# A change to a kernel

A Trainium2 kernel in raw Bass for eight cores. Each change is traced through the code before it is run; then its result is given, and at the end why.

## The inputs

From the reference program:

~~~python
kernel_name = 'mk_macaron_d1_jaxref_1024_391525'
def setup_inputs(seed: int = 0):
    np.random.seed(seed)
    _w = jnp.asarray
    def _L0_attn_setup():
        import jax, jax.numpy as jnp
        import numpy as np
        H = 16
        WIN = 256
        key = jax.random.key(seed)
        k1, k2, k3, k4 = jax.random.split(key, 4)
        B, N, C = (2, 4096, 1024)
        x = jax.random.normal(k1, (B, N, C), dtype=jnp.float32)
        w_qkv = jax.random.normal(k2, (C, 3 * C), dtype=jnp.float32) * 0.02
        w_proj = jax.random.normal(k3, (C, C), dtype=jnp.float32) * 0.02
        b_proj = jax.random.normal(k4, (C,), dtype=jnp.float32) * 0.02
        return {'x': x, 'w_qkv': w_qkv, 'w_proj': w_proj, 'b_proj': b_proj}
    _L0_attn_in = _L0_attn_setup()
    def _L0_ffn_setup():
        import jax, jax.numpy as jnp
        import numpy as np
        B, S, H, E = (4, 2048, 1024, 8)
        key = jax.random.key(seed)
        k1, k2, k3 = jax.random.split(key, 3)
        scale_w = 1.0 / np.sqrt(H)
        return {'x': jax.random.normal(k1, (B, S, H), dtype=jnp.float32), 'router_w': jax.random.normal(k2, (H, E), dtype=jnp.float32) * scale_w, 'router_b': jnp.zeros((E,), dtype=jnp.float32), 'expert_w': jax.random.normal(k3, (E, H, H), dtype=jnp.float32) * scale_w, 'expert_b': jnp.zeros((E, H), dtype=jnp.float32)}
    _L0_ffn_in = _L0_ffn_setup()
    _d = {
        "L0_attn_x": _L0_attn_in["x"],
        "L0_attn_w_qkv": _L0_attn_in["w_qkv"],
        "L0_attn_w_proj": _L0_attn_in["w_proj"],
        "L0_attn_b_proj": _L0_attn_in["b_proj"],
        "L0_ffn_router_w": _L0_ffn_in["router_w"],
        "L0_ffn_router_b": _L0_ffn_in["router_b"],
        "L0_ffn_expert_w": _L0_ffn_in["expert_w"],
        "L0_ffn_expert_b": _L0_ffn_in["expert_b"],
    }
    _x0 = _d["L0_attn_x"]
    _d["L0_attn_x"] = jax.random.normal(jax.random.fold_in(jax.random.key(seed), 1), (32, 2048, 1024), dtype=_x0.dtype)
    del _x0
    return _d
~~~

## The kernel

This version passes the check below. Parts that the changes do not touch are left out, as marked.

~~~python
import numpy as np
import concourse.bass as bass
import concourse.mybir as mybir
from concourse.bass_utils import run_bass_kernel_spmd
F32 = mybir.dt.float32
BF16 = mybir.dt.bfloat16
U32 = mybir.dt.uint32
I32 = mybir.dt.int32
AF = mybir.ActivationFunctionType
ALU = mybir.AluOpType
AX = mybir.AxisListType
B_TOT, S, DM = 32, 2048, 1024
H, DH = 16, 64
NCORE = 8
NSEQ = B_TOT // NCORE
NB = S // 128
NBLK = NSEQ * NB
KC = DM // 128
NE = 8
EPS = 1e-5
NT = NSEQ * S
BAT = 4
NBAT = NBLK // BAT
NPAGE = NBLK + NE - 1
FAR = 1.0e9
LAG = 3
TURN = 2
R_XA = 5
R_XNA = 12
U0, U1 = -20, 4 * NBLK + 28
def chunks_of(b):
    return [c for c in range(3) if 0 <= b % NB + c - 1 < NB]
def fill_units():
    out = []
    for u in range(U0, U1):
        g, j = (u + 12) // 8, (u + 12) % 8
        old = u - TURN
        if 0 <= old < 4 * NBLK:
# ... lines 39 to 41 left out
        for kind, at in (("t2", -17), ("t3", 12)):
# ... lines 43 to 53 left out
        for half, at in ((0, LAG + 4), (1, LAG + 5)):
# ... lines 55 to 57 left out
def by_dve(kind, which):
    return kind in ("proj", "lg", "rk", "t", "t2", "t3")
UNITS = fill_units()
PARTS = {p: i for i, p in enumerate(
    [(27, "P"), (28, "P"), (29, "P"), (29, "Y"), (30, "P"), (32, "P"), (33, "P"), (33, "Y"), (34, "P"), (34, "X"),
     (34, "Y"), (35, "P"), (36, "P"), (37, "P"), (37, "Y"), (38, "P"), (38, "X")])}
UNIT_AT = {(kind, which): i for i, (_, _, kind, which) in enumerate(UNITS)}
BY_ACT = [0]
BY_DVE = [0]
# ... lines 67 to 69 left out
STEP_UNITS = {(u, at): [] for u in range(U0, U1) for at in range(2)}
for _i, _x in enumerate(UNITS):
    STEP_UNITS[_x[0], _x[1]].append(_i)
NUNIT = 3
def unit_bank(i):
    return 5 + i % NUNIT
class Queue:
    def __init__(self, eng):
        self.e = eng
        self.seen = {}
    def wait_ge(self, sem, n):
        if n > self.seen.get(sem.name, 0):
            self.e.wait_ge(sem, n)
            self.seen[sem.name] = n
    def landed(self, sems, i):
        if i >= 0:
            self.wait_ge(sems[i % len(sems)], 16 * (i // len(sems) + 1))
    def landed_upto(self, sems, n):
        for j in range(len(sems)):
            done = len(range(j, n, len(sems)))
            self.wait_ge(sems[j], 16 * done)
class K:
    pass
def unit_done(q, k, kind, which):
    q.wait_ge(k.s_u, UNIT_AT[kind, which] + 1)
def unit_out(q, k, i):
    _, _, kind, which = UNITS[i]
    if by_dve(kind, which):
        q.wait_ge(k.s_ud, BY_DVE[i] + 1)
    else:
        q.wait_ge(k.s_ua, BY_ACT[i] + 1)
def const_layout():
    at, out = 0, {}
    for name, n in (("desc", BAT * NE), ("tri", 72), ("p128", 1), ("evec", NE), ("eps", 1), ("none", NPAGE), ("tok", 2 * NBLK),
                    ("ln2", 1), ("zero", 1)):
        out[name] = (at, at + n)
        at += n
    return out, at
CONST, NCONST = const_layout()
def build_nc():
    nc = bass.Bass("TRN2", target_bir_lowering=False)
    k = K()
    k.x_d = nc.dram_tensor("x", [NT, DM], F32, kind="ExternalInput").ap()
    k.y_d = nc.dram_tensor("y", [NT + 512, DM], F32, kind="ExternalOutput").ap()
    k.wqkv_d = nc.dram_tensor("wqkv", [128, KC, 3 * DM], F32, kind="ExternalInput").ap()
    k.wproj_d = nc.dram_tensor("wproj", [128, KC, DM], F32, kind="ExternalInput").ap()
    k.bproj_d = nc.dram_tensor("bproj", [1, DM], F32, kind="ExternalInput").ap()
    k.rw_d = nc.dram_tensor("rw", [128, KC, NE], F32, kind="ExternalInput").ap()
    k.rb_d = nc.dram_tensor("rb", [1, NE], F32, kind="ExternalInput").ap()
    k.ew_d = nc.dram_tensor("ew", [16, 128, NE, 512], F32, kind="ExternalInput").ap()
    k.eb_d = nc.dram_tensor("eb", [2, NE * 512], F32, kind="ExternalInput").ap()
    k.cf_d = nc.dram_tensor("cf", [128, NCONST], F32, kind="ExternalInput").ap()
    k.cb_d = nc.dram_tensor("cb", [128, 640], BF16, kind="ExternalInput").ap()
    k.xs_d = nc.dram_tensor("xs", [NPAGE * 128, DM], BF16, kind="ExternalOutput").ap()
    k.ys_d = nc.dram_tensor("ys", [NPAGE * 128, DM], BF16, kind="ExternalOutput").ap()
    k.x2_d = nc.dram_tensor("x2", [NT + 512, DM], BF16, kind="ExternalOutput").ap()
    k.meta_d = nc.dram_tensor("meta", [NPAGE * 128, 2], F32, kind="ExternalOutput").ap()
    k.wkc_d = nc.dram_tensor("wkc", [16, 128, NE * 512], BF16, kind="ExternalOutput").ap()
    k.ebc_d = nc.dram_tensor("ebc", [2, 128, NE * 512], BF16, kind="ExternalOutput").ap()
    held = []
    def sb(name, shape, dtype):
        t = nc.sbuf_tensor(name, shape, dtype)
        held.append(t)
        return t.__enter__()
    def drop(n):
        while len(held) > n:
            held.pop().__exit__(None, None, None)
    def sem(name):
        s = nc.semaphore(name)
        held.append(s)
        return s.__enter__()
    def sems(name, n):
        return [sem(f"{name}{i}") for i in range(n)]
    k.cf = sb("cf_sb", [128, NCONST], F32)
    k.cb = sb("cb_sb", [128, 640], BF16)
    k.rw = sb("rw_sb", [128, KC, NE], BF16)
    k.rb = sb("rb_sb", [128, NE], F32)
    k.bproj = sb("bproj_sb", [128, DM], BF16)
    k.slot = sb("slot", [128, 2, NBLK], U32)
    k.gate = sb("gate", [128, 2, NBLK], F32)
    k.tabcol = sb("tabcol", [128, 2], BF16)
# ... lines 151 to 154 left out
    k.inv = sb("inv", [128, 3, 2, 1], F32)
    k.nmi = sb("nmi", [128, 2, 2], F32)
# ... lines 157 to 175 left out
    k.lc = sb("lc", [128, NE], F32)
    k.nxt = sb("nxt", [128, 1], F32)
    k.te = sb("te", [128, NE], F32)
    k.tf = sb("tf", [128, 1], F32)
    k.nmin = sb("nmin", [128, 4, 4], F32)
    k.sums = sb("sums", [128, 4, 4], F32)
    k.rec = sb("rec", [128, 4, 4], F32)
    k.meta = sb("meta_sb", [128, NBLK, 2], F32)
    k.mz = sb("meta_zero", [128, 2 * NPAGE], F32)
    shared = len(held)
    k.wk = [[sb(f"wk{i}", [128, NE * 512], BF16) for i in range(16)], [None] * 16]
    k.eb = [[sb(f"eb{i}_sb", [128, NE * 512], BF16) for i in range(2)], [None] * 2]
    experts = len(held)
    k.xa = sb("xa", [128, R_XA, DM], F32)
    k.xna = sb("xna", [128, R_XNA, DM], BF16)
    k.xnaT = sb("xnaT", [128, 2, KC, 128], BF16)
    drop(experts)
    k.xpg = [sb("xpg", [128, 3, DM], BF16), None]
    k.xsT = [sb("xsT", [128, 2, KC, 128], BF16), None]
    k.yst = sb("yst", [128, 3, DM], BF16)
    drop(shared)
    k.ysg = sb("ysg", [128, 2, DM], BF16)
    k.xb = sb("xb", [128, 2, DM], F32)
    k.xn2 = sb("xn2", [128, 2, DM], BF16)
    k.xnT = sb("xnT", [128, 2, KC, 256], BF16)
    k.wv = sb("wv", [128, KC, DM], BF16)
    k.v = sb("vtok", [128, 8, DM], BF16)
    k.x1 = sb("x1", [128, 8, DM], BF16)
    k.xn3 = sb("xn3", [128, 8, DM], BF16)
    k.kT = sb("kT", [128, KC, 6 * 128], BF16)
    k.qT = sb("qT", [128, KC, 6 * 128], BF16)
    k.p = sb("p", [128, 4, 4 * 384], BF16)
    k.pT = sb("pT", [128, 4, 12, 128], BF16)
    k.wp = sb("wp", [128, KC, DM], BF16)
    k.aT = sb("aT", [128, 2, KC, 128], BF16)
    k.xn3T = sb("xn3T", [128, 2, KC, 128], BF16)
    k.wqk = sb("wqk", [128, KC, 2 * DM], BF16)
    drop(shared)
    for i in range(9):
        k.wk[1][i] = sb(f"wl{i}", [128, NE * 512], BF16)
    k.z = sb("z", [128, 3, DM], F32)
    sb("unused", [128, 2, DM], BF16)
    for i in range(9, 12):
        k.wk[1][i] = sb(f"wl{i}", [128, NE * 512], BF16)
    for i in range(2):
        k.eb[1][i] = sb(f"el{i}_sb", [128, NE * 512], BF16)
    k.x2g = sb("x2g", [128, 4, DM], BF16)
    k.yo = sb("yo", [128, 3, DM], F32)
    k.xsT[1] = sb("xlT", [128, 2, KC, 128], BF16)
    k.xpg[1] = sb("xlg", [128, 3, DM], BF16)
    k.mt = sb("mt", [128, NPAGE, 2], F32)
    k.me = sb("me", [128, NPAGE], F32)
    k.ix = sb("ix", [128, NPAGE], U32)
    sb("unused2", [128, 2048 - 16 * NPAGE], mybir.dt.uint8)
    for i in range(12, 16):
        k.wk[1][i] = sb(f"wl{i}", [128, NE * 512], BF16)
    drop(shared)
    ps = nc.psum_tensor("PS", [128, 4096], F32)
# ... lines 234 to 236 left out
    pt = nc.psum_tensor("PT", [128, 8192], BF16)
    held.append(pt)
    k.pt = pt.__enter__()
    k.s_c = sems("const", 5)
    k.s_eb = sems("expert_bias", 2)
    k.s_wk = sems("expert_w", 16)
    k.s_wl = sem("expert_w_again")
    k.s_el = sem("expert_bias_again")
    k.s_wb = sems("attn_w", 4)
    k.s_xa = sems("xa_in", R_XA)
    k.s_tp = sem("xa_turned")
    k.s_xe = sem("xa_T")
    k.s_sc = [sems("scatterA", R_XNA), sems("scatterC", 8)]
    k.s_xpg = sems("page_in", 3)
    k.s_pgT = sem("page_turned")
    k.s_pge = sem("page_evicted")
    k.s_ys = sems("ys_out", 3)
    k.s_tr = sem("table_turned")
    k.s_tab = sem("table_row")
    k.s_g = sems("ysg_in", 2)
    k.s_xb = sems("xb_in", 2)
    k.s_x2o = sems("x2_out", 8)
    k.s_mz = sem("meta_zero")
    k.s_mzo = sem("meta_cleared")
    k.s_ms = sems("meta_out", 8)
    k.s_mt = sems("meta_in", 3)
    k.s_wc = sem("expert_copy")
    k.s_x2g = sems("x2_gathered", 4)
    k.s_ix = sem("page_tokens")
    k.s_z = sem("x2_with_bias")
    k.s_y = sems("y_out", 3)
    k.s_mv = sems("ln_stats", 3)
    k.s_inv = sems("ln_inv", 3)
    k.s_xn = sems("ln_done", 3)
    k.s_lg = sem("logits")
    k.s_ls = sem("logits_shifted")
# ... lines 273 to 278 left out
    k.s_xl = sem("experts_done")
# ... lines 280 to 299 left out
    return nc
def bank(k, i, off=0, width=512):
    return k.ps[:, 512 * i + off:512 * i + off + width]
def cf(k, name, p=128):
    a, b = CONST[name]
    return k.cf[0:p, a:b]
def logit_cols(m):
    return 512 * (m % 2)
def rank_cols(m):
    return 512 * (2 + m % 2)
GROUPS = [(0, 8), (8, 40), (40, NPAGE)]
class ExpertOffsets:
    def __init__(self, eng):
        self.e = eng
        self.reg = eng.alloc_register("expert")
    def load(self, entry):
        self.e.reg_load(self.reg, entry)
        return self.e.snap(self.reg, min_val=0, max_val=(NE - 1) * 512)
    def give_back(self, v, aps):
        for ap in aps:
            self.e.free_register(bass.RegisterHandle(self.e.lower_ap(ap).regref, self.e.engine))
        self.e.free_register(self.e.lower_val(v * 2))
        self.e.free_register(v.val)
def tensor_program(q, k):
    t = q.e
    def logits(b, src, at):
        for kk in range(KC):
            i = t.matmul(k.ps[:, at:at + NE], src[:, kk, :], k.rw[:, kk, :], start=(kk == 0), stop=(kk == KC - 1))
        return i
    def ranks(m, at):
        q.wait_ge(k.s_oh, m + 1)
        oh = k.oh[:, m % 2, :, :]
        tri, ones = k.cb[:, 0:128], k.cb[:, 128:256]
        for j in range(BAT + 1):
            out = k.ps[:, at + NE * j:at + NE * (j + 1)]
            if j < BAT:
                i = t.matmul(out, tri, oh[:, j, :], start=True, stop=(j == 0))
            for a in range(j):
                i = t.matmul(out, ones, oh[:, a, :], start=(a == 0 and j == BAT), stop=(a == j - 1))
        return i
    def turn_page(n):
        c = n // NPAGE
        q.landed(k.s_xpg, n)
        q.wait_ge(k.s_pge, n - 1)
        for kk in range(KC):
            at = 1024 * (6 + n % 2) + 128 * kk
            m = t.transpose(k.pt[:, at:at + 128], k.xpg[c][:, n % 3, 128 * kk:128 * kk + 128], k.cb[:, 256:384])
        m.then_inc(k.s_pgT, 1)
    offsets = ExpertOffsets(t)
    def experts(c):
        q.wait_ge(k.s_te, c + 1)
        q.wait_ge(k.s_e, 16 * NBLK * c)
        t.matmul(k.ps[0:1, 0:128], k.tabcol[:, c:c + 1], k.cb[:, 256:384], start=True, stop=True).then_inc(k.s_tr, 1)
        q.wait_ge(k.s_tab, c + 1)
        v = offsets.load(k.tabrow[0:1, c, 0:1])
        turn_page(c * NPAGE)
        for i in range(NPAGE):
            n = c * NPAGE + i
            if i + 1 < NPAGE:
                turn_page(n + 1)
            if i == 0:
                for j in range(16 * (c == 0)):
                    q.wait_ge(k.s_wk[j], 16)
                if c:
                    q.wait_ge(k.s_wl, 256)
            q.wait_ge(k.s_pge, n + 1)
            q.wait_ge(k.s_bias, 2 * (n - 3) + 2)
            aps = [k.wk[c][j][:, bass.ds(v, 512)] for j in range(16)]
            ahead = None
            for kk in range(KC):
                for half in range(2):
                    m = t.matmul(bank(k, 2 * (n % 3) + half), k.xsT[c][:, n % 2, kk, :], aps[2 * kk + half],
                                 start=(kk == 0), stop=(kk == KC - 1))
                if kk == 3 and i + 1 < NPAGE:
                    ahead = offsets.load(k.tabrow[0:1, c, i + 1:i + 2])
            m.then_inc(k.s_xl, 1)
            offsets.give_back(v, aps)
            v = ahead
# ... lines 378 to 394 left out
        for at, n, j in runs:
# ... lines 396 to 407 left out
    def unit(i):
        _, _, kind, which = UNITS[i]
# ... lines 410 to 413 left out
        if kind == "t":
# ... lines 415 to 417 left out
            for j in range(n):
                at = 128 * (pair * n + j)
                m = t.transpose(k.pt[:, 1024 * out + 128 * j:1024 * out + 128 * j + 128], k.p[:, old % 4, at:at + 128], ident)
        elif kind == "t2":
            b = which[0]
            q.wait_ge(k.s_xn[1], b + 1)
            for j in range(KC):
                m = t.transpose(k.pt[:, 1024 * out + 128 * j:1024 * out + 128 * j + 128], k.xn2[:, b % 2, 128 * j:128 * j + 128], ident)
        elif kind == "t3":
            b = which[0]
            q.wait_ge(k.s_xn[2], b + 1)
            for j in range(KC):
                m = t.transpose(k.pt[:, 1024 * out + 128 * j:1024 * out + 128 * j + 128], k.xn3[:, b % 8, 128 * j:128 * j + 128], ident)
        elif kind == "lg":
            b = which[0]
            unit_out(q, k, UNIT_AT["t3", (b, 0)])
            m = logits(b, k.xn3T[:, b % 2, :, :], 512 * out)
        elif kind == "rk":
            m = ranks(which[0], 512 * out)
        elif kind == "qk":
            g, j = which
            f0 = 2 * (j // 2) + 8 * (j % 2)
            for blk in (2 * g, 2 * g + 1):
                unit_out(q, k, UNIT_AT["t2", (blk, 0)])
            q.landed(k.s_wb[j % 2:j % 2 + 1], 0)
            for a in range(2):
                for kk in range(KC):
                    m = t.matmul(bank(k, out, 256 * a, 256), k.wqk[:, kk, 128 * (f0 + a):128 * (f0 + a + 1)],
                                 k.xnT[:, g % 2, kk, :], start=(kk == 0), stop=(kk == KC - 1))
        elif kind == "v":
            b, half = which
            q.landed(k.s_wb[2:3], 0)
            for kk in range(KC):
                m = t.matmul(bank(k, out), k.xnT[:, b // 2 % 2, kk, 128 * (b % 2):128 * (b % 2) + 128],
                             k.wv[:, kk, 512 * half:512 * half + 512], start=(kk == 0), stop=(kk == KC - 1))
        else:
            b, half = which
            q.landed(k.s_wb[3:4], 0)
            q.wait_ge(k.s_at, 2 * b + 2)
            for kk in range(KC):
                m = t.matmul(bank(k, out), k.aT[:, b % 2, kk, :], k.wp[:, kk, 512 * half:512 * half + 512],
                             start=(kk == 0), stop=(kk == KC - 1))
        m.then_inc(k.s_u, 1)
    def pv(u):
# ... lines 462 to 477 left out
    def turn_xa(b):
        q.wait_ge(k.s_xn[0], b + 1)
        q.wait_ge(k.s_xe, b - 1)
        for kk in range(KC):
            at = 1024 * (4 + b % 2) + 128 * kk
            m = t.transpose(k.pt[:, at:at + 128], k.xna[:, b % R_XNA, 128 * kk:128 * kk + 128], k.cb[:, 256:384])
        m.then_inc(k.s_tp, 1)
    for b in range(NBLK + 5):
        if b >= 8 and b % 4 == 0:
# ... lines 487 to 491 left out
        if 1 <= b <= NBLK:
            q.wait_ge(k.s_xe, b)
            m, j = (b - 1) // BAT, (b - 1) % BAT
            if j == 0:
# ... lines 496 to 512 left out
def vector_program(q, k):
    v = q.e
    turn = [0]
    def stats(which, n, src, u=None):
        j = turn[0] = 1 - turn[0]
        v.bn_stats(k.mv6[:, j, 0:6], src[:, 0:512])
        v.bn_stats(k.mv6[:, j, 6:12], src[:, 512:1024])
        if u is not None:
            route_part(u, "Y")
        v.drain()
        q.wait_ge(k.s_inv[which] if which else k.s_xn[0], n - 1)
        v.bn_aggr(k.mva[:, which, n % 2, :], k.mv6[:, j, :]).then_inc(k.s_mv[which], 1)
    def norm(which, n, out, src):
        q.wait_ge(k.s_inv[which], n + 1)
        v.tensor_scalar(out, src, k.mva[:, which, n % 2, 0:1], k.inv[:, which, n % 2, :],
                        op0=ALU.subtract, op1=ALU.mult).then_inc(k.s_xn[which], 1)
    def route_reset():
        for x in (k.cnt, k.lim, k.cur, k.lc, k.nxt, k.te):
            v.memset(x[:, :], 0.0)
        v.drain()
    def bat(ap, n=BAT):
        p, f = ap.ap[0], ap.ap[-1]
        return bass.AP(ap.tensor, ap.offset, [list(p), [0, n], list(f)])
    def per(ap, n=NE):
        p, f = ap.ap[0], ap.ap[-1]
        return bass.AP(ap.tensor, ap.offset, [list(p), list(f), [0, n]])
# ... lines 539 to 606 left out
    def take_ranks(at):
        return v.tensor_tensor(k.rk[:, :, :], k.ps[:, at:at + (BAT + 1) * NE], bat(k.cnt[:, :], BAT + 1), op=ALU.add)
    def route1(m):
        for part in range(6):
            choose(m, part)
            if part < 5:
                v.drain()
    def route2(m):
        for part in range(13):
            place(m, part)
            if part < 12:
                v.drain()
    def route_part(u, where):
        for (r, at), part in PARTS.items():
            if at == where and (u - r) % 16 == 0 and 0 <= (u - r) // 16 < NBAT:
                m = NBAT + (u - r) // 16
                if part < 5:
                    choose(m, part + 1)
                else:
                    place(m, part - 4)
                return True
        return False
    def table(c):
        v.tensor_tensor(k.te[:, :], k.te[:, :], cf(k, "evec"), op=ALU.mult)
        v.drain()
        v.tensor_reduce(k.tf[:, :], k.te[:, :], axis=AX.X, op=ALU.add)
        v.drain()
        v.tensor_copy(k.tabcol[:, c:c + 1], k.tf[:, :]).then_inc(k.s_te, 1)
        q.wait_ge(k.s_tr, c + 1)
        v.tensor_copy(k.tabrow[0:1, c, :], k.ps[0:1, 0:128]).then_inc(k.s_tab, 1)
    offsets = ExpertOffsets(v)
    def bias(i):
        n = i
        at = offsets.load(k.tabrow[0:1, 0, i:i + 1])
        aps = [k.eb[0][half][:, bass.ds(at, 512)] for half in range(2)]
        q.wait_ge(k.s_xl, n + 1)
        q.landed(k.s_ys, n - 3)
        for half in range(2):
            v.tensor_tensor(k.yst[:, n % 3, 512 * half:512 * half + 512], bank(k, 2 * (n % 3) + half), aps[half],
                            op=ALU.add).then_inc(k.s_bias, 1)
        offsets.give_back(at, aps)
    def tokens(g):
        a, b = GROUPS[g]
        q.landed(k.s_mt[g:g + 1], 0)
        v.scalar_tensor_tensor(k.me[:, a:b], k.mt[:, a:b, 0], 0.5, cf(k, "none")[:, a:b], op0=ALU.is_le, op1=ALU.mult)
        v.drain()
        v.scalar_tensor_tensor(k.ix[:, a:b], k.mt[:, a:b, 0], -1.0, k.me[:, a:b], op0=ALU.add,
                               op1=ALU.add).then_inc(k.s_ix, 1)
    def gated_bias(i):
        at = offsets.load(k.tabrow[0:1, 1, i:i + 1])
        aps = [k.eb[1][half][:, bass.ds(at, 512)] for half in range(2)]
        q.landed(k.s_x2g, i)
        q.wait_ge(k.s_bias, 2 * (NPAGE + i - 3) + 2)
        for half in range(2):
            h = slice(512 * half, 512 * half + 512)
            m = v.scalar_tensor_tensor(k.z[:, i % 3, h], aps[half], k.mt[:, i, 1:2], k.x2g[:, i % 4, h],
                                       op0=ALU.mult, op1=ALU.add)
        m.then_inc(k.s_z, 1)
        offsets.give_back(at, aps)
    def finish(i):
        n = NPAGE + i
        q.wait_ge(k.s_xl, n + 1)
        q.wait_ge(k.s_z, i + 1)
        q.landed(k.s_y, i - 3)
        for half in range(2):
            h = slice(512 * half, 512 * half + 512)
            v.scalar_tensor_tensor(k.yo[:, i % 3, h], bank(k, 2 * (n % 3) + half), k.mt[:, i, 1:2], k.z[:, i % 3, h],
                                   op0=ALU.mult, op1=ALU.add).then_inc(k.s_bias, 1)
    def row_min(u, pair):
        w = 128 * len(chunks_of(u // 4))
        q.wait_ge(k.s_s, 2 * u + pair + 1)
        v.tensor_reduce(k.nmin[:, u % 4, 2 * pair:2 * pair + 2],
                        bass.AP(k.ps, 1024 * pair, [[4096, 128], [512, 2], [1, w]]),
                        axis=AX.X, op=ALU.min).then_inc(k.s_m, 1)
    def recip(u):
        q.wait_ge(k.s_e, 4 * u + 4)
        q.wait_ge(k.s_pn, u - 3)
        v.reciprocal(k.rec[:, u % 4, :], k.sums[:, u % 4, :]).then_inc(k.s_rc, 1)
        if route_part(u + 1, "P"):
            v.drain()
    def first_residual(b):
        q.landed(k.s_g, b)
        q.landed(k.s_xb, b)
        q.landed(k.s_x2o, b - 8)
        v.scalar_tensor_tensor(k.x1[:, b % 8, :], k.ysg[:, b % 2, :], k.gate[:, 0, b:b + 1], k.xb[:, b % 2, :],
                               op0=ALU.mult, op1=ALU.add).then_inc(k.s_x1, 1)
    def evict(i):
        _, _, kind, which = UNITS[i]
        src = bank(k, unit_bank(i))
# ... lines 696 to 714 left out
        elif kind == "lg":
            b = which[0]
            m, j = NBAT + b // BAT, b % BAT
            if j == 0:
                q.wait_ge(k.s_ex, m - 1)
            m = v.tensor_tensor(k.lg[:, m % 2, j, :], src[:, 0:NE], k.rb[:, :], op=ALU.add)
        elif kind == "rk":
            m = take_ranks(512 * unit_bank(i))
        else:
            b, half = which
            q.wait_ge(k.s_xbp, b + 1)
            x = k.x1[:, b % 8, 512 * half:512 * half + 512]
            m = v.tensor_tensor(x, x, src, op=ALU.add)
        m.then_inc(k.s_ud, 1)
    def evict_all(u, at, last):
        for i in STEP_UNITS[u, at]:
            kind, which = UNITS[i][2:]
            if by_dve(kind, which) and (kind == "proj") == last:
                evict(i)
    for i in range(5):
        q.landed(k.s_c[i:i + 1], 0)
    v.memset(k.mz[:, :], 0.0).then_inc(k.s_mz, 1)
    v.tensor_copy(k.meta[:, :, :], cf(k, "tok"))
    route_reset()
    for b in range(NBLK + 6):
        if b < NBLK:
            q.landed(k.s_xa, b)
            stats(0, b, k.xa[:, b % R_XA, :])
        if b >= 7 and b % 4 == 3:
            route1(b // 4 - 1)
        if b >= 9 and b % 4 == 1:
            route2(b // 4 - 2)
    v.drain()
    table(0)
    q.landed(k.s_eb[0:1], 0)
    q.landed(k.s_eb[1:2], 0)
    q.wait_ge(k.s_tab, 1)
    for i in range(NPAGE):
        bias(i)
    v.drain()
    route_reset()
    for u in range(U0, U1):
        if 0 <= u < 4 * NBLK:
            row_min(u, 0)
        evict_all(u, 0, False)
        if 0 <= u - 1 < 4 * NBLK:
            recip(u - 1)
        elif u > 4 * NBLK and route_part(u, "P"):
            v.drain()
        if u % 4 == 1:
            b = (u + 19) // 4
            if 0 <= b < NBLK:
                v.drain()
                stats(1, b, k.x1[:, b % 8, :], u)
            elif route_part(u, "Y"):
                v.drain()
        if u % 4 == 2:
            b = (u - 10) // 4
            route_part(u, "X")
            v.drain()
            if 0 <= b < NBLK:
                stats(2, b, k.x1[:, b % 8, :], u)
# ... lines 777 to 808 left out
def scalar_program(q, k):
    a = q.e
    def ln_inv(which, n):
        j = n % 2
        q.wait_ge(k.s_mv[which], n + 1)
        a.activation(k.lnv[:, which, j, :], k.mva[:, which, j, 1:2], AF.Ln, bias=cf(k, "eps"), scale=1.0)
        a.drain()
        q.wait_ge(k.s_xn[which], n - 1)
        a.activation(k.inv[:, which, j, :], k.lnv[:, which, j, :], AF.Exp, bias=cf(k, "zero"),
                     scale=-0.5).then_inc(k.s_inv[which], 1)
    def norm0(b):
        j = b % 2
        a.activation(k.nmi[:, j, 0:1], k.mva[:, 0, j, 0:1], AF.Copy, bias=0.0, scale=-1.0)
        a.drain()
        a.activation(k.nmi[:, j, 1:2], k.nmi[:, j, 0:1], AF.Copy, bias=0.0, scale=k.inv[:, 0, j, :])
        a.drain()
        q.landed(k.s_sc[0], b - R_XNA)
        a.activation(k.xna[:, b % R_XNA, :], k.xa[:, b % R_XA, :], AF.Identity, bias=k.nmi[:, j, 1:2],
                     scale=k.inv[:, 0, j, :]).then_inc(k.s_xn[0], 1)
    def router_exp(m):
        q.wait_ge(k.s_ls, m + 1)
        q.wait_ge(k.s_rt, m - 1)
        a.activation(k.ex[:, m % 2, :, :], k.lg[:, m % 2, :, :], AF.Exp, bias=cf(k, "ln2"), scale=1.0).then_inc(k.s_ex, 1)
    def store_ys(i):
        n = i
        q.wait_ge(k.s_bias, 2 * n + 2)
        a.dma_start(k.ys_d[128 * i:128 * i + 128, :], k.yst[:, n % 3, :]).then_inc(k.s_ys[n % 3], 16)
    def exp(u, h):
        w = 128 * len(chunks_of(u // 4))
        q.wait_ge(k.s_m, 2 * u + h // 2 + 1)
        if u >= 4:
            unit_done(q, k, "t", (u - 4, 1))
        a.activation(k.p[:, u % 4, w * h:w * (h + 1)], bank(k, h, 0, w), AF.Exp, bias=k.nmin[:, u % 4, h:h + 1],
                     scale=-1.0, accum_out=k.sums[:, u % 4, h:h + 1]).then_inc(k.s_e, 1)
    def evict(i):
        _, _, kind, which = UNITS[i]
        src = bank(k, unit_bank(i))
        q.wait_ge(k.s_u, i + 1)
        if kind == "v":
            b, half = which
            q.wait_ge(k.s_pv, 4 * (b - 6))
            m = a.copy(k.v[:, b % 8, 512 * half:512 * half + 512], src)
# ... lines 851 to 859 left out
    def evict_all(u, at):
        for i in STEP_UNITS[u, at]:
            if not by_dve(*UNITS[i][2:]):
                evict(i)
    def evict_page(n):
        q.wait_ge(k.s_pgT, n + 1)
        q.wait_ge(k.s_xl, n - 1)
        at = 1024 * (6 + n % 2)
        a.copy(k.xsT[n // NPAGE][:, n % 2, :, :], k.pt[:, at:at + 1024]).then_inc(k.s_pge, 1)
    def evict_pv(u):
        b, half = u // 4, u % 4 // 2
        q.wait_ge(k.s_pv, u + 1)
        if b >= 2:
            q.wait_ge(k.s_u, UNIT_AT[("proj", (b - 2, 1))] + 1)
        a.copy(k.aT[:, b % 2, 4 * half:4 * half + 4, :], bank(k, 4)).then_inc(k.s_at, 1)
    for i in range(5):
        q.landed(k.s_c[i:i + 1], 0)
    def evict_xa(b):
        q.wait_ge(k.s_tp, b + 1)
        q.wait_ge(k.s_lg, b - 1)
        at = 1024 * (4 + b % 2)
        a.copy(k.xnaT[:, b % 2, :, :], k.pt[:, at:at + 1024]).then_inc(k.s_xe, 1)
    for b in range(NBLK + 5):
        if b < NBLK:
            ln_inv(0, b)
            norm0(b)
        if 1 <= b <= NBLK:
            evict_xa(b - 1)
        if b >= 8 and b % 4 == 0:
            router_exp(b // 4 - 2)
    evict_page(0)
    for i in range(NPAGE):
        if i + 1 < NPAGE:
            evict_page(i + 1)
        store_ys(i)
    for u in range(U0, U1):
        if 0 <= u < 4 * NBLK:
            exp(u, 0)
            exp(u, 1)
        evict_all(u, 0)
        if 0 <= u < 4 * NBLK:
            exp(u, 2)
            exp(u, 3)
        if (u + 19) % 4 == 0 and 0 <= (u + 19) // 4 < NBLK:
# ... lines 904 to 913 left out
def gpsimd_program(q, k):
    p = q.e
    def expert_weights(j):
        p.dma_start(k.wk[0][j][:, :], k.ew_d[j]).then_inc(k.s_wk[j], 16)
    def expert_biases():
        for j in range(2):
            p.dma_start(k.eb[0][j][:, :], k.eb_d[j:j + 1, :].partition_broadcast(128)).then_inc(k.s_eb[j], 16)
    def scatter(c, b, src):
        p.indirect_dma_start(k.xs_d, bass.IndirectOffsetOnAxis(k.slot[:, c, b:b + 1], 0), src,
                             None).then_inc(k.s_sc[c][b % len(k.s_sc[c])], 16)
    def gather_ys(b):
        p.indirect_dma_start(k.ysg[:, b % 2, :], None, k.ys_d,
                             bass.IndirectOffsetOnAxis(k.slot[:, 0, b:b + 1], 0)).then_inc(k.s_g[b % 2], 16)
    def scatter_meta(b):
        p.indirect_dma_start(k.meta_d, bass.IndirectOffsetOnAxis(k.slot[:, 1, b:b + 1], 0), k.meta[:, b, :],
                             None).then_inc(k.s_ms[b % 8], 16)
    def gather_x2(i):
        q.wait_ge(k.s_ix, 1 + sum(a <= i for a, _ in GROUPS[1:]))
        q.wait_ge(k.s_z, i - 3)
        p.indirect_dma_start(k.x2g[:, i % 4, :], None, k.x2_d,
                             bass.IndirectOffsetOnAxis(k.ix[:, i:i + 1], 0)).then_inc(k.s_x2g[i % 4], 16)
    def scatter_y(i):
        q.wait_ge(k.s_bias, 2 * (NPAGE + i) + 2)
        p.indirect_dma_start(k.y_d, bass.IndirectOffsetOnAxis(k.ix[:, i:i + 1], 0), k.yo[:, i % 3, :],
                             None).then_inc(k.s_y[i % 3], 16)
    def norm_p(u):
        w = 128 * len(chunks_of(u // 4))
        q.wait_ge(k.s_rc, u + 1)
        for h in range(4):
            x = k.p[:, u % 4, w * h:w * (h + 1)]
            m = p.tensor_scalar(x, x, k.rec[:, u % 4, h:h + 1], 1.0, op0=ALU.mult, op1=ALU.mult)
        m.then_inc(k.s_pn, 1)
    def add_bproj(b):
        q.wait_ge(k.s_xn[1], b + 1)
        x = k.x1[:, b % 8, :]
        p.tensor_tensor(x, x, k.bproj[:, :], op=ALU.add).then_inc(k.s_xbp, 1)
    p.dma_start(k.rw[:, :, :], k.rw_d).then_inc(k.s_c[2], 16)
    p.dma_start(k.bproj[:, :], k.bproj_d[0:1, :].partition_broadcast(128)).then_inc(k.s_c[3], 16)
    expert_weights(0)
    for m in range(NBAT):
        if m + 1 < 16:
            expert_weights(m + 1)
        if m == 0:
            expert_biases()
        q.wait_ge(k.s_rt, m + 1)
        for b in range(BAT * m, BAT * (m + 1)):
            scatter(0, b, k.xna[:, b % R_XNA, :])
    q.landed_upto(k.s_sc[0], NBLK)
    q.wait_ge(k.s_lg, NBLK)
    q.wait_ge(k.s_xn[0], NBLK)
    q.wait_ge(k.s_xl, 24)
    p.dma_start(k.wqk[:, :, 0:DM], k.wqkv_d[:, :, 0:DM]).then_inc(k.s_wb[0], 16)
    q.wait_ge(k.s_xl, 44)
    p.dma_start(k.wqk[:, :, DM:2 * DM], k.wqkv_d[:, :, DM:2 * DM]).then_inc(k.s_wb[1], 16)
    q.wait_ge(k.s_xl, NPAGE)
    q.wait_ge(k.s_wc, 16 * 18)
    q.landed_upto(k.s_ys, NPAGE)
    for u in range(U0 - 8, U1):
        if 0 <= u - 1 < 4 * NBLK:
            norm_p(u - 1)
        if (u + 28) % 4 == 0 and 0 <= (u + 28) // 4 < NBLK:
            b = (u + 28) // 4
            q.wait_ge(k.s_x1, b - 1)
            gather_ys(b)
            if b == 1:
                p.dma_start(k.wv[:, :, :], k.wqkv_d[:, :, 2 * DM:3 * DM]).then_inc(k.s_wb[2], 16)
            if b == 2:
                p.dma_start(k.wp[:, :, :], k.wproj_d).then_inc(k.s_wb[3], 16)
        if (u + 17) % 4 == 0 and 0 <= (u + 17) // 4 < NBLK:
            add_bproj((u + 17) // 4)
        for i in range(BAT):
            if (u - 39 - i) % 16 == 0 and 0 <= (u - 39 - i) // 16 < NBAT:
                m = (u - 39 - i) // 16
                b = BAT * m + i
                q.wait_ge(k.s_rt, NBAT + m + 1)
                scatter(1, b, k.xn3[:, b % 8, :])
                q.wait_ge(k.s_mzo, 16)
                q.landed(k.s_ms, b - 8)
                scatter_meta(b)
    q.wait_ge(k.s_u, len(UNITS))
    q.landed_upto(k.s_sc[1], NBLK)
    q.landed_upto(k.s_x2o, NBLK)
    for i in range(NPAGE + 3):
        if i < NPAGE:
            gather_x2(i)
        if i >= 3:
            scatter_y(i - 3)
def sync_program(q, k):
    y = q.e
    def load_xa(b):
        q.wait_ge(k.s_xn[0], b - R_XA + 1)
        y.dma_start(k.xa[:, b % R_XA, :], k.x_d[128 * b:128 * b + 128, :]).then_inc(k.s_xa[b % R_XA], 16)
    def page(c, i):
        n = c * NPAGE + i
        q.wait_ge(k.s_pgT, n - 2)
        y.dma_start(k.xpg[c][:, n % 3, :], k.xs_d[128 * i:128 * i + 128, :]).then_inc(k.s_xpg[n % 3], 16)
    def weights_again(js):
        for j in js:
            y.dma_start(k.wk[1][j][:, :], k.wkc_d[j]).then_inc(k.s_wl, 16)
    def load_xb(b):
        q.wait_ge(k.s_x1, b - 1)
        y.dma_start(k.xb[:, b % 2, :], k.x_d[128 * b:128 * b + 128, :]).then_inc(k.s_xb[b % 2], 16)
    def store_x2(b):
        unit_out(q, k, UNIT_AT["proj", (b, 1)])
        y.dma_start(k.x2_d[128 * b:128 * b + 128, :], k.x1[:, b % 8, :]).then_inc(k.s_x2o[b % 8], 16)
    y.dma_start(k.cf[:, :], k.cf_d).then_inc(k.s_c[0], 16)
    y.dma_start(k.cb[:, :], k.cb_d).then_inc(k.s_c[1], 16)
    y.dma_start(k.rb[:, :], k.rb_d[0:1, :].partition_broadcast(128)).then_inc(k.s_c[4], 16)
    q.wait_ge(k.s_mz, 1)
    y.dma_start(k.meta_d.rearrange("(p a) c -> p (a c)", p=128), k.mz[:, :]).then_inc(k.s_mzo, 16)
    for b in range(NBLK):
        load_xa(b)
    q.landed_upto(k.s_sc[0], NBLK)
    for i in range(NPAGE):
        page(0, i)
        j = i // 3
        if i % 3 == 2 and j < 16:
            q.wait_ge(k.s_wk[j], 16)
            y.dma_start(k.wkc_d[j], k.wk[0][j][:, :]).then_inc(k.s_wc, 16)
        elif i % 3 == 2 and j < 18:
            q.wait_ge(k.s_eb[j - 16], 16)
            y.dma_start(k.ebc_d[j - 16], k.eb[0][j - 16][:, :]).then_inc(k.s_wc, 16)
    q.wait_ge(k.s_xl, NPAGE)
    q.landed_upto(k.s_ys, NPAGE)
    q.wait_ge(k.s_wc, 16 * 18)
    for u in range(U0 - 8, U1):
# ... lines 1040 to 1049 left out
        if u == 4 * NBLK - 6:
            unit_done(q, k, "t3", (NBLK - 5, 0))
            for b in range(NBLK - 8, NBLK - 4):
                q.landed(k.s_x2o, b)
            q.wait_ge(k.s_xn[2], NBLK - 4)
            weights_again((7,))
        if u == 4 * NBLK + 1:
# ... lines 1057 to 1061 left out
            for j in range(2):
                y.dma_start(k.eb[1][j][:, :], k.ebc_d[j]).then_inc(k.s_el, 16)
        if u == 4 * NBLK + 9:
            q.landed_upto(k.s_x2o, NBLK)
            q.wait_ge(k.s_xn[2], NBLK)
            weights_again((8,))
    q.wait_ge(k.s_u, len(UNITS))
    q.landed_upto(k.s_sc[1], NBLK)
    for i in range(3):
        page(1, i)
    q.landed_upto(k.s_x2o, NBLK)
    q.landed_upto(k.s_ms, NBLK)
    for g, (a, b) in enumerate(GROUPS):
        y.dma_start(k.mt[:, a:b, :],
                    k.meta_d[128 * a:128 * b, :].rearrange("(n p) c -> p n c", p=128)).then_inc(k.s_mt[g], 16)
    for i in range(3, NPAGE):
        page(1, i)
    q.landed_upto(k.s_y, NPAGE)
def _pm_kf(w):
    f = w.shape[1]
    return np.ascontiguousarray(w.reshape(KC, 128, f).transpose(1, 0, 2))
def _pm_ew(w):
    return np.ascontiguousarray(
        w.reshape(NE, KC, 128, 2, 512).transpose(1, 3, 2, 0, 4).reshape(16, 128, NE, 512))
def _consts():
    import ml_dtypes
    r = np.arange(128)
    cfa = np.zeros((128, NCONST), np.float32)
    def put(name, x):
        a, b = CONST[name]
        cfa[:, a:b] = x
    put("desc", np.tile(np.arange(NE, 0, -1), BAT)[None, :])
    tri = np.ones((NE + 1, NE))
    tri[:NE] = np.arange(NE)[:, None] > np.arange(NE)[None, :]
    put("tri", tri.reshape(1, -1))
    put("p128", 128.0 * r[:, None])
    put("evec", 512.0 * np.arange(NE)[None, :])
    put("eps", EPS)
    put("none", NT + 1 + r[:, None] + 128 * (np.arange(NPAGE)[None, :] % 4))
    tok = np.zeros((128, NBLK, 2))
    tok[:, :, 0] = r[:, None] + 128 * np.arange(NBLK)[None, :] + 1
# ... lines 1103 to 1132 left out
~~~

## The check

Each version is built for the chip and then run in the instruction-level simulator with its race detector on. The run must end, and the outputs must be finite and agree with the reference within bounds. A version can fail by a data race, a semaphore race, a deadlock, NaN or inf, wrong values, a read of memory that it has not written, or a refusal by the build. The simulator fills memory that was never written with NaN and refuses most reads of bytes that still belong to an earlier tile.

## Change 1, to the kernel above

~~~diff
--- before.py
+++ after.py
@@ -26,7 +26,7 @@
 LAG = 3
 TURN = 2
 R_XA = 5
-R_XNA = 12
+R_XNA = 4
 U0, U1 = -20, 4 * NBLK + 28
 def chunks_of(b):
     return [c for c in range(3) if 0 <= b % NB + c - 1 < NB]
@@ -124,6 +124,7 @@
     k.ys_d = nc.dram_tensor("ys", [NPAGE * 128, DM], BF16, kind="ExternalOutput").ap()
     k.x2_d = nc.dram_tensor("x2", [NT + 512, DM], BF16, kind="ExternalOutput").ap()
     k.meta_d = nc.dram_tensor("meta", [NPAGE * 128, 2], F32, kind="ExternalOutput").ap()
+    k.info_d = nc.dram_tensor("info", [NPAGE * 128, 4], F32, kind="ExternalOutput").ap()
     k.wkc_d = nc.dram_tensor("wkc", [16, 128, NE * 512], BF16, kind="ExternalOutput").ap()
     k.ebc_d = nc.dram_tensor("ebc", [2, 128, NE * 512], BF16, kind="ExternalOutput").ap()
     held = []
@@ -182,6 +183,7 @@
     k.rec = sb("rec", [128, 4, 4], F32)
     k.meta = sb("meta_sb", [128, NBLK, 2], F32)
     k.mz = sb("meta_zero", [128, 2 * NPAGE], F32)
+    k.info = sb("info_sb", [128, NBLK, 4], F32)
     shared = len(held)
     k.wk = [[sb(f"wk{i}", [128, NE * 512], BF16) for i in range(16)], [None] * 16]
     k.eb = [[sb(f"eb{i}_sb", [128, NE * 512], BF16) for i in range(2)], [None] * 2]
@@ -190,7 +192,10 @@
     k.xna = sb("xna", [128, R_XNA, DM], BF16)
     k.xnaT = sb("xnaT", [128, 2, KC, 128], BF16)
     drop(experts)
-    k.xpg = [sb("xpg", [128, 3, DM], BF16), None]
+    k.xg = sb("xg", [128, 3, DM], F32)
+    k.xpg = [sb("xpg", [128, 2, DM], BF16), None]
+    k.it = sb("it", [128, NPAGE, 4], F32)
+    k.ig = sb("ig", [128, NPAGE], U32)
     k.xsT = [sb("xsT", [128, 2, KC, 128], BF16), None]
     k.yst = sb("yst", [128, 3, DM], BF16)
     drop(shared)
@@ -246,8 +251,13 @@
     k.s_xa = sems("xa_in", R_XA)
     k.s_tp = sem("xa_turned")
     k.s_xe = sem("xa_T")
-    k.s_sc = [sems("scatterA", R_XNA), sems("scatterC", 8)]
+    k.s_sc = [sems("infoA", 4), sems("scatterC", 8)]
     k.s_xpg = sems("page_in", 3)
+    k.s_xg = sems("rows_gathered", 3)
+    k.s_xs = sem("rows_normed")
+    k.s_it = sems("info_in", 3)
+    k.s_ig = sem("row_tokens")
+    k.s_izo = sem("info_cleared")
     k.s_pgT = sem("page_turned")
     k.s_pge = sem("page_evicted")
     k.s_ys = sems("ys_out", 3)
@@ -339,11 +349,17 @@
         return i
     def turn_page(n):
         c = n // NPAGE
-        q.landed(k.s_xpg, n)
+        i = n % NPAGE
+        if c == 0:
+            q.wait_ge(k.s_xs, i + 1)
+            src = k.xpg[0][:, i % 2, :]
+        else:
+            q.landed(k.s_xpg, i)
+            src = k.xpg[1][:, i % 3, :]
         q.wait_ge(k.s_pge, n - 1)
         for kk in range(KC):
             at = 1024 * (6 + n % 2) + 128 * kk
-            m = t.transpose(k.pt[:, at:at + 128], k.xpg[c][:, n % 3, 128 * kk:128 * kk + 128], k.cb[:, 256:384])
+            m = t.transpose(k.pt[:, at:at + 128], src[:, 128 * kk:128 * kk + 128], k.cb[:, 256:384])
         m.then_inc(k.s_pgT, 1)
     offsets = ExpertOffsets(t)
     def experts(c):
@@ -652,6 +668,10 @@
         v.drain()
         v.scalar_tensor_tensor(k.ix[:, a:b], k.mt[:, a:b, 0], -1.0, k.me[:, a:b], op0=ALU.add,
                                op1=ALU.add).then_inc(k.s_ix, 1)
+    def row_tokens(g):
+        a, b = GROUPS[g]
+        q.landed(k.s_it[g:g + 1], 0)
+        v.tensor_scalar(k.ig[:, a:b], k.it[:, a:b, 0], -1.0, 0.0, op0=ALU.add, op1=ALU.max).then_inc(k.s_ig, 1)
     def gated_bias(i):
         at = offsets.load(k.tabrow[0:1, 1, i:i + 1])
         aps = [k.eb[1][half][:, bass.ds(at, 512)] for half in range(2)]
@@ -735,6 +755,9 @@
         q.landed(k.s_c[i:i + 1], 0)
     v.memset(k.mz[:, :], 0.0).then_inc(k.s_mz, 1)
     v.tensor_copy(k.meta[:, :, :], cf(k, "tok"))
+    v.memset(k.info[:, :, :], 0.0)
+    v.drain()
+    v.tensor_copy(k.info[:, :, 0], k.meta[:, :, 0]).then_inc(k.s_mz, 1)
     route_reset()
     for b in range(NBLK + 6):
         if b < NBLK:
@@ -749,6 +772,8 @@
     q.landed(k.s_eb[0:1], 0)
     q.landed(k.s_eb[1:2], 0)
     q.wait_ge(k.s_tab, 1)
+    for g in range(3):
+        row_tokens(g)
     for i in range(NPAGE):
         bias(i)
     v.drain()
@@ -819,11 +844,12 @@
     def norm0(b):
         j = b % 2
         a.activation(k.nmi[:, j, 0:1], k.mva[:, 0, j, 0:1], AF.Copy, bias=0.0, scale=-1.0)
+        a.copy(k.info[:, b, 1:2], k.inv[:, 0, j, :])
         a.drain()
-        a.activation(k.nmi[:, j, 1:2], k.nmi[:, j, 0:1], AF.Copy, bias=0.0, scale=k.inv[:, 0, j, :])
+        a.activation(k.info[:, b, 2:3], k.nmi[:, j, 0:1], AF.Copy, bias=0.0, scale=k.inv[:, 0, j, :])
         a.drain()
-        q.landed(k.s_sc[0], b - R_XNA)
-        a.activation(k.xna[:, b % R_XNA, :], k.xa[:, b % R_XA, :], AF.Identity, bias=k.nmi[:, j, 1:2],
+        q.wait_ge(k.s_tp, b - R_XNA + 1)
+        a.activation(k.xna[:, b % R_XNA, :], k.xa[:, b % R_XA, :], AF.Identity, bias=k.info[:, b, 2:3],
                      scale=k.inv[:, 0, j, :]).then_inc(k.s_xn[0], 1)
     def router_exp(m):
         q.wait_ge(k.s_ls, m + 1)
@@ -887,10 +913,20 @@
             evict_xa(b - 1)
         if b >= 8 and b % 4 == 0:
             router_exp(b // 4 - 2)
+    def norm_page(i):
+        q.landed(k.s_it[sum(a <= i for a, _ in GROUPS) - 1:][:1], 0)
+        q.landed(k.s_xg, i)
+        q.wait_ge(k.s_pgT, i - 1)
+        a.activation(k.xpg[0][:, i % 2, :], k.xg[:, i % 3, :], AF.Identity, bias=k.it[:, i, 2:3],
+                     scale=k.it[:, i, 1:2]).then_inc(k.s_xs, 1)
+    norm_page(0)
+    norm_page(1)
     evict_page(0)
     for i in range(NPAGE):
         if i + 1 < NPAGE:
             evict_page(i + 1)
+        if i + 2 < NPAGE:
+            norm_page(i + 2)
         store_ys(i)
     for u in range(U0, U1):
         if 0 <= u < 4 * NBLK:
@@ -921,6 +957,14 @@
     def scatter(c, b, src):
         p.indirect_dma_start(k.xs_d, bass.IndirectOffsetOnAxis(k.slot[:, c, b:b + 1], 0), src,
                              None).then_inc(k.s_sc[c][b % len(k.s_sc[c])], 16)
+    def scatter_info(b):
+        p.indirect_dma_start(k.info_d, bass.IndirectOffsetOnAxis(k.slot[:, 0, b:b + 1], 0), k.info[:, b, :],
+                             None).then_inc(k.s_sc[0][b % 4], 16)
+    def gather_x(i):
+        q.wait_ge(k.s_ig, sum(a <= i for a, _ in GROUPS))
+        q.wait_ge(k.s_xs, i - 2)
+        p.indirect_dma_start(k.xg[:, i % 3, :], None, k.x_d,
+                             bass.IndirectOffsetOnAxis(k.ig[:, i:i + 1], 0)).then_inc(k.s_xg[i % 3], 16)
     def gather_ys(b):
         p.indirect_dma_start(k.ysg[:, b % 2, :], None, k.ys_d,
                              bass.IndirectOffsetOnAxis(k.slot[:, 0, b:b + 1], 0)).then_inc(k.s_g[b % 2], 16)
@@ -956,15 +1000,21 @@
         if m == 0:
             expert_biases()
         q.wait_ge(k.s_rt, m + 1)
+        if m == 0:
+            q.wait_ge(k.s_mz, 2)
+            q.wait_ge(k.s_izo, 32)
         for b in range(BAT * m, BAT * (m + 1)):
-            scatter(0, b, k.xna[:, b % R_XNA, :])
+            q.wait_ge(k.s_xn[0], b + 1)
+            scatter_info(b)
     q.landed_upto(k.s_sc[0], NBLK)
     q.wait_ge(k.s_lg, NBLK)
     q.wait_ge(k.s_xn[0], NBLK)
-    q.wait_ge(k.s_xl, 24)
-    p.dma_start(k.wqk[:, :, 0:DM], k.wqkv_d[:, :, 0:DM]).then_inc(k.s_wb[0], 16)
-    q.wait_ge(k.s_xl, 44)
-    p.dma_start(k.wqk[:, :, DM:2 * DM], k.wqkv_d[:, :, DM:2 * DM]).then_inc(k.s_wb[1], 16)
+    for i in range(NPAGE):
+        gather_x(i)
+        if i == 24:
+            p.dma_start(k.wqk[:, :, 0:DM], k.wqkv_d[:, :, 0:DM]).then_inc(k.s_wb[0], 16)
+        if i == 44:
+            p.dma_start(k.wqk[:, :, DM:2 * DM], k.wqkv_d[:, :, DM:2 * DM]).then_inc(k.s_wb[1], 16)
     q.wait_ge(k.s_xl, NPAGE)
     q.wait_ge(k.s_wc, 16 * 18)
     q.landed_upto(k.s_ys, NPAGE)
@@ -1003,10 +1053,9 @@
     def load_xa(b):
         q.wait_ge(k.s_xn[0], b - R_XA + 1)
         y.dma_start(k.xa[:, b % R_XA, :], k.x_d[128 * b:128 * b + 128, :]).then_inc(k.s_xa[b % R_XA], 16)
-    def page(c, i):
-        n = c * NPAGE + i
-        q.wait_ge(k.s_pgT, n - 2)
-        y.dma_start(k.xpg[c][:, n % 3, :], k.xs_d[128 * i:128 * i + 128, :]).then_inc(k.s_xpg[n % 3], 16)
+    def page(i):
+        q.wait_ge(k.s_pgT, NPAGE + i - 2)
+        y.dma_start(k.xpg[1][:, i % 3, :], k.xs_d[128 * i:128 * i + 128, :]).then_inc(k.s_xpg[i % 3], 16)
     def weights_again(js):
         for j in js:
             y.dma_start(k.wk[1][j][:, :], k.wkc_d[j]).then_inc(k.s_wl, 16)
@@ -1021,11 +1070,18 @@
     y.dma_start(k.rb[:, :], k.rb_d[0:1, :].partition_broadcast(128)).then_inc(k.s_c[4], 16)
     q.wait_ge(k.s_mz, 1)
     y.dma_start(k.meta_d.rearrange("(p a) c -> p (a c)", p=128), k.mz[:, :]).then_inc(k.s_mzo, 16)
+    zero = k.info_d.rearrange("(p a) c -> p (a c)", p=128)
+    for half in range(2):
+        y.dma_start(zero[:, 2 * NPAGE * half:2 * NPAGE * (half + 1)], k.mz[:, :]).then_inc(k.s_izo, 16)
     for b in range(NBLK):
         load_xa(b)
     q.landed_upto(k.s_sc[0], NBLK)
+    q.wait_ge(k.s_xe, NBLK)
+    for g, (a, b) in enumerate(GROUPS):
+        y.dma_start(k.it[:, a:b, :],
+                    k.info_d[128 * a:128 * b, :].rearrange("(n p) c -> p n c", p=128)).then_inc(k.s_it[g], 16)
     for i in range(NPAGE):
-        page(0, i)
+        q.wait_ge(k.s_xl, i - 2)
         j = i // 3
         if i % 3 == 2 and j < 16:
             q.wait_ge(k.s_wk[j], 16)
@@ -1068,14 +1124,14 @@
     q.wait_ge(k.s_u, len(UNITS))
     q.landed_upto(k.s_sc[1], NBLK)
     for i in range(3):
-        page(1, i)
+        page(i)
     q.landed_upto(k.s_x2o, NBLK)
     q.landed_upto(k.s_ms, NBLK)
     for g, (a, b) in enumerate(GROUPS):
         y.dma_start(k.mt[:, a:b, :],
                     k.meta_d[128 * a:128 * b, :].rearrange("(n p) c -> p n c", p=128)).then_inc(k.s_mt[g], 16)
     for i in range(3, NPAGE):
-        page(1, i)
+        page(i)
     q.landed_upto(k.s_y, NPAGE)
 def _pm_kf(w):
     f = w.shape[1]
~~~

### Trace

**1. The diff in order.**
- `R_XNA` 12→4: `xna` has 4 slots.
- New DRAM `info_d`, SBUF `info` (64×16 = 1024 bytes per partition).
- Overlay after `drop(experts)`: `xg`, a 2-slot `xpg[0]`, `it`, `ig`, then `xsT[0]`, `yst`.
- Semaphores `s_xg`, `s_xs`, `s_it`, `s_ig`, `s_izo`; `s_sc[0]` becomes 4 long.
- Tensor: `turn_page` sources change.
- DVE: `row_tokens`, `info` initialisation, a second `s_mz` increment.
- ACT: `norm0` writes `info` columns 1 and 2; `norm_page` is new.
- GpSimd: `scatter_info`, `gather_x`; the `wqk` loads lose their `s_xl` waits.
- Sync: clears `info_d`, loads `it`; `page` serves the second round only.

**2. Ring of 4 in `xna`.** `norm0(b)` now waits `q.wait_ge(k.s_tp, b - R_XNA + 1)`. At b=4 that is 1, so `turn_xa(0)` has read slot 0. At b=63 it is 60, so block 59 is turned. ACT runs `evict_xa(b-1)` after `norm0(b)`, and the tensor engine needs only earlier evictions (`s_xe` ≥ b-1). The scatter no longer reads `xna`. Closed.

**3. Initialising `info`.** DVE does `memset(info)`, a drain, then `tensor_copy` into column 0. That copy reads `k.meta`, written before the same drain. `route_reset` ends in `v.drain()` before any statistics. ACT's first write of `info[:, 0, 1:2]` follows `q.wait_ge(k.s_mv[which], n + 1)`, which the later `bn_aggr` meets. The memset is therefore ordered before ACT.

**4. `norm0`, ACT neighbours.** For b=0, j=0, the ACT stream is:
- `activation(lnv…)`, `drain`, `wait s_xn`, `activation(k.inv[:, 0, 0, :], … AF.Exp …).then_inc(s_inv[0])`;
- `activation(k.nmi[:, 0, 0:1], mva…)`;
- `a.copy(k.info[:, b, 1:2], k.inv[:, 0, j, :])`;
- `a.drain()`.

Does anything order the copy's read of `inv` after its write? The old code's first ACT read of `inv` was the second `nmi` activation, after `a.drain()`. The copy stands before that drain. ACT does not wait on `s_inv[0]` anywhere between. Only one unrelated `nmi` activation separates the two.

The Trainium skill, on VectorE, says the pipeline flush does not make a same-engine read-after-write safe, and that a stale ScalarE result used as a following operand was measured too. It also reports that one intervening DVE op hid the stale read on the chip. That is an observation for DVE, not a stated order for ScalarE. Strict FIFO gives start order, not visibility of the result. The read has no drain and no semaphore, so it is an unordered pair at b=0 and at every b through 63. Finding one.

**5. Rest of `norm0`.** `info[:, b, 2:3]` is written after the first drain and read as bias after the second. Its `scale=k.inv` is past a drain. `scatter_info(b)` waits `s_xn[0]` ≥ b+1, an increment behind both drains. Closed.

**6. Clearing `info_d`.** The view is [128, 71·4 = 284]; two halves of 142 columns each read `mz`, which is [128, 142]. GpSimd waits `s_izo` ≥ 32, the full total of both DMAs, before the first scatter. Every row read into `it` is thus written. Sync waits `s_mz` ≥ 1, met by the memset of `mz`, the first increment in DVE order. Closed.

**7. Page pipeline.** `gather_x(3)` waits `s_xs` ≥ 1, so `norm_page(0)` has freed `xg` slot 0. `norm_page(2)` waits `s_pgT` ≥ 1, so page 0 is turned out of `xpg` slot 0. ACT runs `norm_page(0)`, `norm_page(1)`, `evict_page(0)`, then `evict_page(1)`, `norm_page(2)`, `store_ys(0)`. The tensor engine needs `s_xs` 3 for page 2, which comes before `store_ys(0)` blocks. The last page, 70, is normed at i=68. No cycle shows here. `row_tokens` clamps empty rows to 0, so gathers stay in bounds.

**8. Second round.** `page(i)` waits `s_pgT` ≥ 71+i-2, the turn of the page three before it once i ≥ 3, and `turn_page` uses `i % 3` with `landed(k.s_xpg, i)`. Consistent. Round one no longer writes `xs_d`; padding rows that round two's scatter misses are unwritten, but the old first round also read pages whose padding nothing had written. No new kind of read.

**9. The overlay against `wqk`.** Offsets from `shared`: `wk` 131072 + `eb` 16384 puts `xg` at 147456. `xg` takes 12288 and `xpg` 4096, so `it` starts at 163840, followed by `ig`, `xsT` and `yst`.

In the attention layout the tensors before `wqk` are: 4096+8192+4096+8192 = 24576; `wv`, `v`, `x1`, `xn3` 65536 → 90112; `kT`, `qT`, `p`, `pT` 49152 → 139264; `wp` 16384 → 155648; `aT`, `xn3T` 8192 → 163840. `wqk` starts at 163840, exactly on `it`. The old overlay, 6144+4096+6144 = 16384, ended exactly there.

**10. When `wqk` is loaded.** After `gather_x(24)`, which waits `s_xs` ≥ 22, GpSimd issues the load of `wqk[:, :, 0:DM]`. Its kk=0 run covers 163840..165887: all 1136 bytes of `it`, the 284 of `ig`, and the head of `xsT[0]`. `norm_page(24)` still reads `k.it[:, 24, 1:2]` and `2:3`; `gather_x(25)` reads `ig[:, 25:26]`; ACT writes and the tensor engine reads `xsT`. Later runs land on `yst`. No wait orders the DMA against them. Finding two, which would also corrupt scales and row indices.

**11. Space.** Phase two's peak grows only by the 1024 bytes of `info`; several shared tensors are in left-out lines, so the total cannot be formed.

**12. Forecast.** The undrained read of `inv` is met first, at block 0, on every schedule. The `wqk` load over live `it`, `ig`, `xsT` and `yst` follows at page 24. Both are accesses to the same bytes that nothing orders, so a data race is expected. If the first were tolerated because of the intervening activation, the second would still be reported, with corrupted indices or values as its other possible symptom.

Verdict before the run: it fails with a data race (chance of passing: 3 in 100).

### Result

The version failed with a data race.

~~~text
RaceCondition: Single-core race (core 0)
READ(inv) without proper synchronization with prior op WRITE(inv) which is Activation instruction #2, but this READ is only synchronized with Activation instructions through #1.
Prior Instruction I-38687 : ACT Activation out=[dt.float32@inv_set:[[6, 128], [1, 1]]] in=[dt.float32@lnv_set:[[6, 128], [1, 1]], dt.float32@cf_sb_set+314:[[315, 128], [1, 1]], -0.5, 0] func=ActivationFunctionType.Exp  update:S[ln_inv0]++1
Current Instruction I-38689 : ACT TensorCopy out=[dt.float32@info_sb_set+1:[[256, 128], [1, 1]]] in=[dt.float32@inv_set:[[6, 128], [1, 1]]] 
~~~

## Trying a fix

Step 4 found this: I-38687 is the `Exp` write of `inv`, Activation instruction #2, and I-38689 the `info` column 1 copy, covered only through #1. The copy belongs behind the first drain. Step 10's `wqk` loads must wait until `it`, `ig`, `xsT` and `yst` are dead.

~~~diff
--- before.py
+++ after.py
@@ -845,6 +845,6 @@
         j = b % 2
         a.activation(k.nmi[:, j, 0:1], k.mva[:, 0, j, 0:1], AF.Copy, bias=0.0, scale=-1.0)
+        a.drain()
         a.copy(k.info[:, b, 1:2], k.inv[:, 0, j, :])
-        a.drain()
         a.activation(k.info[:, b, 2:3], k.nmi[:, j, 0:1], AF.Copy, bias=0.0, scale=k.inv[:, 0, j, :])
         a.drain()
@@ -1012,11 +1012,9 @@
     for i in range(NPAGE):
         gather_x(i)
-        if i == 24:
-            p.dma_start(k.wqk[:, :, 0:DM], k.wqkv_d[:, :, 0:DM]).then_inc(k.s_wb[0], 16)
-        if i == 44:
-            p.dma_start(k.wqk[:, :, DM:2 * DM], k.wqkv_d[:, :, DM:2 * DM]).then_inc(k.s_wb[1], 16)
     q.wait_ge(k.s_xl, NPAGE)
     q.wait_ge(k.s_wc, 16 * 18)
     q.landed_upto(k.s_ys, NPAGE)
+    p.dma_start(k.wqk[:, :, 0:DM], k.wqkv_d[:, :, 0:DM]).then_inc(k.s_wb[0], 16)
+    p.dma_start(k.wqk[:, :, DM:2 * DM], k.wqkv_d[:, :, DM:2 * DM]).then_inc(k.s_wb[1], 16)
     for u in range(U0 - 8, U1):
         if 0 <= u - 1 < 4 * NBLK:
~~~

The first drain now orders `inv` before the copy, and the second still precedes `s_xn[0]`, on which `scatter_info` waits. `s_xl` at `NPAGE` and the landed `s_ys` end every use of the bytes under `wqk`. Both semaphore counts stay 16 and no space is added. The remaining risk is an unseen use in a left-out line or a fault in the gather path that the early stop hid. Chance of passing: 80 in 100.

The patched version passed the check.

The run confirms that the patched version passes; it was not run on a chip. The drain move cures the reported race and keeps the change's design. The `wqk` hunk was never tested alone, so its need rests on the address arithmetic. It gives up the overlap of both loads with the expert pages, although the runs of `kk` 3 to 7 start at 176128, above the end of `yst`, and could stay early.

## Why change 1 failed

The rule is that, TensorE apart, engine order alone does not order one compute instruction's read after another's write on the same engine; the message shows it for ScalarE, and the Trainium skill's VectorE page agrees. Before the change the first ACT read of `inv` was the second `nmi` activation, behind `norm0`'s first drain.

Chip harm is unclear: the skill measured a ScalarE accumulator output read stale by the next op, but says one intervening DVE op removed the staleness. Here one `nmi` activation intervenes on ScalarE, for which that measurement does not speak; not run.

The trace in hindsight. The forecast was right, and step 4 decided it. One detail of step 4 is false: its stream for b=0 lists a `wait s_xn`, but the count there is -1, so `wait_ge` emits nothing; the racing pair is the same.

The second fault, the `wqk` load over live `it`, `ig`, `xsT` and `yst` (steps 9 and 10), was not reported by any run, since the first race stopped the check. The patched version does not have it: both loads now follow the waits for `s_xl` at NPAGE and for the `ys` stores. Step 11 left its total open because of left-out lines.

To carry over. When an instruction is inserted between a ScalarE producer and the drain that protected its first reader, check that the new reader stands behind that drain too, or behind another drain or a wait that covers the producer. When an early load's target shares space with a grown overlay, recompute where the overlay's tensors end and where the target starts.
